# A change to a kernel

A Trainium2 kernel in Tile. Each change is traced through the code before it is run; then its result is given, and at the end why.

## The inputs

From the reference program:

~~~python
kernel_name = 'mk_adj_preln_d2_adj_512_5e125e'
~~~

The reference program's inputs, by name, type and shape:

~~~text
x: float32 [128, 128, 512]
adj: float32 [128, 128, 128]
L0_gnn_W1: float32 [1024, 512]
L0_gnn_b1: float32 [1024]
L0_gnn_gamma: float32 [1024]
L0_gnn_beta: float32 [1024]
L0_gnn_W2: float32 [512, 1024]
L0_gnn_b2: float32 [512]
L1_gnn_W: float32 [512, 1024]
~~~

## The kernel

This version passes the check below.

~~~python
from contextlib import ExitStack
import concourse.bass as bass
import concourse.tile as tile
from concourse import mybir
from concourse._compat import with_exitstack
FP = mybir.dt.float32
FR = mybir.dt.float32r
AF = mybir.ActivationFunctionType
ALU = mybir.AluOpType
AX = mybir.AxisListType
PSUM = bass.MemoryType.PSUM
DRAM = bass.MemoryType.DRAM
EPS_LN = 1e-5
EPS_DEG = 1e-6
TINY = 1.1754943508222875e-38
DOWN = 1.0 - 2.0**-13
ONE_UP = 1.0 + 2.0**-12
@with_exitstack
def gnn_kernel(
    ctx: ExitStack,
    tc: tile.TileContext,
    x: bass.AP,
    adj: bass.AP,
    w1t: bass.AP,
    b1: bass.AP,
    gamma: bass.AP,
    beta: bass.AP,
    w2t: bass.AP,
    b2: bass.AP,
    wt: bass.AP,
    out: bass.AP,
):
    nc = tc.nc
    N, C, D = x.shape
    DH = w1t.shape[1]
    P = 128
    B = 32
    Q = P // B
    KD, KH = D // P, DH // P
    assert C == P and D == 512 and DH == 2 * D
    ADD, SUB, MUL, MAX, AND = ALU.add, ALU.subtract, ALU.mult, ALU.max, ALU.bitwise_and
    copy = nc.scalar.activation
    HALVES = slice(0, 512), slice(512, 1024)
    const = ctx.enter_context(tc.tile_pool(name="const", bufs=1))
    left = ctx.enter_context(tc.tile_pool(name="left", bufs=1))
    pool = ctx.enter_context(tc.tile_pool(name="pool", bufs=1))
    dram = ctx.enter_context(tc.tile_pool(name="dram", bufs=3, space=DRAM))
    psum = ctx.enter_context(tc.tile_pool(name="psum", bufs=6, space=PSUM))
    def bank(name):
        return psum.tile([P, 512], FP, tag="w", name=name)
    def small_bank(name):
        return psum.tile([P, 512], FP, tag="n", name=name, bufs=2)
    b1_bc = const.tile([P, DH], FP, name="b1_bc")
    b2_bc = const.tile([P, D], FP, name="b2_bc")
    c0 = const.tile([P, D], FP, name="c0")
    gb = const.tile([P, 2, KH], FP, name="gb")
    eps = const.tile([P, 1], FP, name="eps")
    eps_root = const.tile([P, 1], FP, name="eps_root")
    nc.vector.memset(eps, EPS_LN)
    class Half:
        def __init__(self, name):
            self.name = name
            self.raw = const.tile([P, KD, 512], FP, tag=name + "d", name=name + "r")
            self.h, self.l = (const.tile([P, KD, 512], FP, tag=name + m, name=name + m).bitcast(FR)
                              for m in "hl")
            self.d = None
        def up(self, i, eng=nc.scalar):
            t = self.raw[:, 2 * i : 2 * i + 2]
            if eng is nc.scalar:
                copy(t, t, AF.Copy, scale=4096.0)
            else:
                eng.tensor_scalar(t, t, 4096.0, None, MUL)
        def high(self, i):
            c = slice(2 * i, 2 * i + 2)
            copy(self.h[:, c], self.raw[:, c], AF.Copy, scale=DOWN / 4096.0)
        def low(self, i):
            c = slice(2 * i, 2 * i + 2)
            nc.vector.scalar_tensor_tensor(self.l[:, c], self.h[:, c], -4096.0, self.raw[:, c], MUL, ADD)
        def rest(self, i, eng=nc.vector):
            if self.d is None:
                self.d = const.tile([P, KD, 512], FP, tag=self.name + "d", name=self.name + "d").bitcast(FR)
            c = slice(2 * i, 2 * i + 2)
            eng.tensor_tensor(self.d[:, c], self.l[:, c], self.h[:, c], SUB)
    w1, w2, w3 = ([Half(f"w{n}{i}") for i in range(2)] for n in (1, 2, 3))
    def load_w1(half, i):
        src = w1t.rearrange("(k p) h -> p k h", p=P)
        c = slice(2 * i, 2 * i + 2)
        nc.sync.dma_start(out=w1[half].raw[:, c], in_=src[:, c, HALVES[half]])
    def load_w2(half):
        src = w2t.rearrange("(j k a) o -> j a k o", j=Q, a=B)
        for j in range(Q):
            nc.sync.dma_start(out=w2[half].raw[B * j : B * (j + 1)],
                              in_=src[j, :, KD * half : KD * (half + 1)])
    def load_w3(half):
        src = wt.rearrange("(n j k a) o -> n j a k o", n=2, j=Q, a=B)
        for j in range(Q):
            nc.sync.dma_start(out=w3[half].raw[B * j : B * (j + 1)], in_=src[1 - half, j])
    def scale_w2(k, eng):
        t = w2[k // KD].raw[:, k % KD]
        if eng is nc.scalar:
            copy(t, t, AF.Copy, scale=vector_of(1, k))
        else:
            eng.tensor_scalar(t, t, vector_of(1, k), None, MUL)
    def load_bias(dst, src):
        nc.sync.dma_start(out=dst, in_=src.partition_broadcast(P))
    def load_affine():
        for j in range(Q):
            for i, v in enumerate((beta, gamma)):
                nc.gpsimd.dma_start(
                    out=gb[B * j : B * (j + 1), i].rearrange("a (l m) -> a l m", m=2),
                    in_=v.rearrange("(l a) (j m) -> j a l m", a=B, j=Q)[j])
        nc.gpsimd.tensor_scalar(gb[:, 1], gb[:, 1], 4096.0, None, MUL)
    def vector_of(i, k):
        c = 2 * (k % 4) + k // 4
        return gb[:, i, c : c + 1]
    BETA = []
    def beta_row(k):
        if not BETA:
            BETA.append(bank("pc"))
        nc.tensor.matmul(BETA[0], vector_of(0, k).to_broadcast([P, P]), w2[k // KD].raw[:, k % KD],
                         start=(k == 0), stop=(k == KH - 1))
    def beta_out():
        nc.vector.tensor_copy(c0, BETA[0])
    X, ADJ, ADJB, ANT = {}, {}, {}, {}
    def load_blocks(dst, src, queue=nc.sync):
        for j in range(Q):
            queue.dma_start(
                out=dst[B * j : B * (j + 1)].rearrange("b (i a) -> b i a", a=B),
                in_=src.rearrange("(i b) (j a) -> j b i a", b=B, a=B)[j],
            )
    def load_x(g):
        X[g] = pool.tile([P, D], FP, tag="x", name="x_t", bufs=6)
        nc.sync.dma_start(out=X[g], in_=x[g])
    def load_adj(g):
        ADJ[g] = pool.tile([P, P], FP, tag="adj", name="adj_t")
        nc.sync.dma_start(out=ADJ[g], in_=adj[g])
    def load_adjb(g, queue=nc.sync):
        ADJB[g] = pool.tile([P, P], FP, tag="adjb", name="adjb", bufs=2)
        load_blocks(ADJB[g], adj[g], queue)
    STATS = {}
    def sums(key, src, junk, width, func=AF.Identity):
        STATS[key] = t = pool.tile([P, 8], FP, tag=f"st{key[0]}", name="st", bufs=2)
        copy(junk, src, func, accum_out=t[:, 0:1])
        copy(t[:, 1:2], t[:, 0:1], AF.Copy, scale=-1.0 / width)
    def spread(key, src, junk, width):
        t = STATS[key]
        copy(junk, src, AF.Square, bias=t[:, 1:2], accum_out=t[:, 2:3])
        copy(t[:, 3:4], t[:, 2:3], AF.Sqrt, bias=eps, scale=1.0 / width)
    def scales(g, kind):
        t = STATS[kind, g]
        nc.vector.reciprocal(t[:, 4:5], t[:, 3:4])
        nc.vector.tensor_tensor(t[:, 5:6], t[:, 1:2], t[:, 4:5], MUL)
    def normalise(key, dst, src, func):
        t = STATS.pop(key)
        copy(dst, src, func, bias=t[:, 5:6], scale=t[:, 4:5])
    SB, HT, S, DN, H0, Z, PZ, SPLIT = ({} for _ in range(8))
    def mean_operator(g):
        a = ADJ.pop(g)
        deg = pool.tile([P, 1], FP, tag="deg", name="deg", bufs=2)
        nc.vector.tensor_reduce(deg, a, AX.X, ADD)
        nc.vector.tensor_scalar(deg, deg, EPS_DEG, 1.0 / 4096.0, MAX, MUL)
        nc.vector.reciprocal(deg, deg)
        nc.vector.tensor_scalar(a, a, deg, None, MUL)
        ADJ[g] = a
    def mean_out(g):
        ANT[g] = trip_out(ADJ.pop(g), "an")
    def mean_in(g):
        d = ANT[g]
        ANT[g] = pool.tile([P, P], FP, tag="anb", name="anb")
        load_blocks(ANT[g], d)
    def mean_transpose(g):
        anb = ANT[g]
        full = pool.tile([P, P], FP, tag="ant", name="ant")
        nc.vector.transpose(full, anb)
        parts = pool.tile([P, 3, P], FP, tag="anp", name="anp").bitcast(FR)
        ANT[g] = h, l, d = [parts[:, i] for i in range(3)]
        copy(h, full, AF.Copy, scale=DOWN / 4096.0)
        def rest():
            nc.vector.scalar_tensor_tensor(l, h, -4096.0, full, MUL, ADD)
            nc.vector.scalar_tensor_tensor(d, h, -4097.0, full, MUL, ADD)
        SPLIT["an", g] = rest
    def mean_rest(g):
        SPLIT.pop(("an", g))()
    def incidence(g):
        HT[g] = at = pool.tile([P, P], FP, tag="ht", name="adjt")
        nc.vector.transpose(at, ADJB.pop(g))
        SB[g] = sb = pool.tile([P, P + 1], FP, tag="sb", name="sb")
        nc.vector.tensor_copy(sb[:, P : P + 1], at[:, 0:1])
        nc.vector.tensor_scalar(at, at, 0.0, None, ALU.not_equal)
        cnt = pool.tile([P, 1], FP, tag="cnt", name="cnt", bufs=2)
        nc.vector.tensor_reduce(cnt, at, AX.X, ADD)
        nc.vector.tensor_scalar(cnt, cnt, 1.0, None, MAX)
        nc.vector.reciprocal(cnt, cnt)
        nc.vector.tensor_scalar(sb[:, :P], at, cnt, None, MUL)
    def node_matrix(g):
        ps = small_bank("ps_s")
        nc.tensor.matmul(ps[:, : P + 1], HT.pop(g), SB.pop(g), start=True, stop=True)
        s = pool.tile([P, P + 1], FP, tag="s", name="s", bufs=4)
        copy(s, ps[:, : P + 1], AF.Copy)
        S[g] = s[:, :P]
        DN[g] = s[:, P : P + 1]
    def node_scale(g):
        inv = pool.tile([P, 1], FP, tag="inv", name="inv", bufs=2)
        w = DN[g]
        nc.vector.tensor_scalar(inv, w, TINY, None, MAX)
        nc.vector.reciprocal(inv, inv)
        DN[g] = dn = pool.tile([P, 2], FP, tag="dinv", name="dinv", bufs=6)
        nc.vector.scalar_tensor_tensor(dn[:, 0:1], w, 0.0, inv, ALU.is_gt, MUL)
        nc.vector.tensor_scalar(dn[:, 1:2], dn[:, 0:1], ONE_UP, None, MUL)
    def x_sums(g, tag="B"):
        H0[g] = pool.tile([P, D], FP, tag=tag, name="h0")
        sums((1, g), X[g], H0[g], D)
        spread((1, g), X[g], H0[g], D)
    def x_norm(g):
        normalise((1, g), H0[g], X[g], AF.Relu)
    def residual(g, eng=nc.gpsimd):
        eng.tensor_tensor(X[g], X[g], H0[g], ADD)
        eng.tensor_tensor(X[g], X[g], b2_bc, ADD)
    def conv1_nodes(g):
        PZ[g] = z = small_bank("pz")
        for k in range(KD):
            nc.tensor.matmul(z[:, k * P : (k + 1) * P], H0[g][:, k * P : (k + 1) * P], S[g],
                             start=True, stop=True)
    def conv1_high(g, early=False):
        if early:
            z = [left.tile([P, KD, P], FP, tag=f"h{i}", name="z") for i in (1, 2, 3)]
        else:
            z = left.tile([P, 3, KD, P], FP, tag="z", name="z")
            z = [z[:, i] for i in range(3)]
        z = [v.bitcast(FR) for v in z]
        h, l, d = (v.rearrange("p k c -> p (k c)") for v in z)
        pz = PZ.pop(g)
        copy(h, pz, AF.Copy, scale=DOWN)
        Z[g] = [lambda k, v=v: v[:, k, :] for v in z]
        def low():
            nc.vector.tensor_tensor(l, pz, h, SUB)
        def rest():
            nc.vector.scalar_tensor_tensor(d, h, 2.0**-12, l, MUL, SUB)
        PZ[g] = low, rest
    def conv1_low(g):
        PZ[g][0]()
    def conv1_rest(g):
        PZ.pop(g)[1]()
    def product(left, halves, main, name):
        kk = KD * len(halves)
        def right(m, k):
            return getattr(halves[k // KD], "hld"[m])[:, k % KD, :]
        pm, pd = bank(name + "m"), bank(name + "d")
        for i in range(2):
            for k in range(kk):
                nc.tensor.matmul(pm, left[i](k), right(i, k), start=(i == 0 and k == 0),
                                 stop=(i == 1 and k == kk - 1))
        main(pm)
        for k in range(kk):
            nc.tensor.matmul(pd, left[2](k), right(2, k), start=(k == 0),
                             stop=(k == kk - 1), skip_group_check=True)
        return pd
    R, PR, NT, N_LEFT, G, PG, PY, H3, H3T, H_LEFT, GB, PB, OP = ({} for _ in range(13))
    def conv1_weights(g, half):
        PR[g, half] = product(Z[g], w1[half : half + 1], lambda pm: PY.update({(g, half): pm}), "r")
    def conv1_main(g, half):
        if half == 0:
            R[g] = pool.tile([P, DH], FP, tag="r", name="r")
        copy(R[g][:, HALVES[half]], PY.pop((g, half)), AF.Copy, scale=DN[g][:, 1:2])
    def conv1_out(g, half, eng=nc.gpsimd):
        cols = HALVES[half]
        r, dn = R[g][:, cols], DN[g]
        nc.vector.scalar_tensor_tensor(r, PR.pop((g, half)), dn[:, 0:1], r, MUL, ADD)
        eng.tensor_tensor(r, r, b1_bc[:, cols], ADD)
    def inner_sums(g):
        sums((2, g), R[g], R[g], DH, AF.Relu)
        spread((2, g), R[g], pool.tile([P, DH], mybir.dt.bfloat16, tag="junk", name="junk"), DH)
    def inner_norm(g):
        normalise((2, g), R[g], R[g], AF.Identity)
    def trip_out(src, name):
        d = dram.tile(list(src.shape), FP, tag=name + "d", name=name + "_scratch")
        nc.sync.dma_start(out=d, in_=src)
        return d
    def trip_in(d, tag, name):
        width = d.shape[1]
        t = (left if tag == "t2" else pool).tile([P, Q, width // P, B], FP, tag=tag, name=name + "b")
        for j in range(Q):
            nc.sync.dma_start(out=t[B * j : B * (j + 1)].rearrange("b i k a -> b i (k a)"),
                              in_=d.rearrange("(i b) (j e) -> j b i e", b=B, j=Q)[j])
        return t
    def turned(t, tag, name):
        nt = left.tile([P, t.shape[2], P], FP, tag=tag, name=name + "t")
        nc.vector.transpose(nt.rearrange("p k (i b) -> p k i b", b=B),
                            t.rearrange("p i k a -> p k i a"))
        return nt
    def inner_out(g):
        NT[g] = trip_out(R.pop(g), "n")
    def inner_in(g):
        NT[g] = trip_in(NT[g], "t2", "n")
    def split_high(key, a, tags):
        h, l, d = ([list(a.shape), FP, tag, key[0] + m] for tag, m in zip(tags, "hld"))
        def part(shape, dtype, tag, name):
            return left.tile(shape, dtype, tag=tag, name=name).bitcast(FR)
        h = part(*h)
        copy(h, a, AF.Copy, scale=DOWN)
        def low(eng=nc.gpsimd):
            SPLIT[key] = part(*l)
            eng.tensor_tensor(SPLIT[key], a, h, SUB)
        def rest():
            low = SPLIT.pop(key)
            t = part(*d)
            nc.vector.scalar_tensor_tensor(t, h, 2.0**-12, low, MUL, SUB)
            return [lambda k, v=v: v[:, k] for v in (h, low, t)] if len(a.shape) > 2 else (h, low, t)
        return low, rest
    def inner_turn(g):
        NT[g] = turned(NT[g], "t1", "n")
    def inner_high(g):
        NT[g] = split_high(("n", g), NT[g], ("t3", "t2", "t1"))
    def inner_low(g, *eng):
        NT[g][0](*eng)
    def inner_rest(g):
        N_LEFT[g] = NT.pop(g)[1]()
    def conv2_weights(g):
        PG[g] = product(N_LEFT.pop(g), w2, lambda pm: PY.update({g: pm}), "g")
    def conv2_main(g):
        G[g] = t = pool.tile([P, D], FP, tag="A", name="g")
        copy(t, PY.pop(g), AF.Copy, scale=ONE_UP)
    def conv2_weights_out(g):
        nc.vector.tensor_tensor(G[g], PG.pop(g), G[g], ADD)
    def conv2_bias(g, eng=nc.gpsimd):
        eng.tensor_tensor(G[g], G[g], c0, ADD)
    def conv2_nodes(g):
        PY[g] = py = small_bank("py")
        nc.tensor.matmul(py, S.pop(g), G.pop(g), start=True, stop=True)
    def conv2_out(g):
        nc.vector.scalar_tensor_tensor(X[g], PY.pop(g), DN.pop(g)[:, 0:1], X[g], MUL, ADD)
    def layer1_sums(g):
        H3[g] = pool.tile([P, D], FP, tag="A", name="h3")
        sums((3, g), X[g], H3[g], D)
    def layer1_spread(g):
        spread((3, g), X[g], H3[g], D)
    def layer1_norm(g):
        normalise((3, g), H3[g], X[g], AF.Relu)
    def layer1_trip_out(g):
        H3T[g] = trip_out(H3.pop(g), "h")
    def layer1_trip_in(g):
        H3T[g] = trip_in(H3T[g], "hbt", "h")
    def layer1_turn(g):
        H3T[g] = turned(H3T[g], "h1", "h")
    def layer1_high(g):
        H3T[g] = split_high(("h", g), H3T[g], ("h2", "h3", "h1"))
    def layer1_low(g):
        H3T[g][0](nc.vector)
    def layer1_rest(g):
        H_LEFT[g] = H3T.pop(g)[1]()
    def layer1_mean(g):
        GB[g] = t = pool.tile([P, D], FP, tag="junk", name="gb_t")
        PB[g] = product(H_LEFT[g], w3[:1],
                        lambda pm: copy(t, pm, AF.Copy, scale=ONE_UP), "b")
    def layer1_mean_out(g):
        nc.vector.tensor_tensor(GB[g], PB.pop(g), GB[g], ADD)
    def layer1_mean_high(g):
        GB[g] = split_high(("b", g), GB[g], ("h2", "h3", "h1"))
    def layer1_mean_low(g):
        GB[g][0]()
    def layer1_mean_rest(g):
        GB[g] = GB[g][1]()
    def layer1_self(g):
        OP[g] = product(H_LEFT.pop(g), w3[1:], lambda pm: PB.update({g: pm}), "a")
    def layer1_self_main(g):
        o = pool.tile([P, D], FP, tag="hbt", name="o")
        copy(o, PB.pop(g), AF.Copy, scale=ONE_UP)
        OP[g] = o, OP[g]
    def aggregate(g):
        for i, (left, right) in enumerate(zip(ANT.pop(g), GB.pop(g))):
            nc.tensor.matmul(OP[g] if i == 2 else PB[g], left, right, start=False, stop=i > 0,
                             skip_group_check=True)
    def finish(g):
        o, pd = OP.pop(g)
        nc.vector.tensor_tensor(o, pd, o, ADD)
        nc.vector.scalar_tensor_tensor(o, o, 0.0, X.pop(g), MAX, ADD)
        nc.sync.dma_start(out=out[g], in_=o)
    def step(s, extra={}, done=()):
        def do(f, g, *a):
            if 0 <= g < N and f not in done:
                f(g, *a)
            for x in extra.get(f.__name__ + "".join(map(str, a)), ()):
                x()
        do(mean_in, s - 3)
        do(load_adj, s - 2)
        do(layer1_turn, s - 3)
        do(layer1_self_main, s - 4)
        do(layer1_high, s - 3)
        do(conv2_bias, s - 2)
        do(layer1_low, s - 3)
        do(layer1_rest, s - 3)
        do(finish, s - 4)
        do(load_x, s + 2)
        do(conv1_weights, s, 0)
        do(conv1_main, s, 0)
        do(conv1_out, s, 0)
        do(conv1_weights, s, 1)
        do(conv1_main, s, 1)
        do(node_matrix, s + 1)
        do(conv1_out, s, 1)
        do(conv2_nodes, s - 2)
        do(conv2_out, s - 2)
        do(conv1_nodes, s + 1)
        do(conv1_high, s + 1)
        do(inner_turn, s - 1)
        do(layer1_sums, s - 2)
        do(inner_high, s - 1)
        do(inner_low, s - 1)
        do(layer1_spread, s - 2)
        do(scales, s - 2, 3)
        do(conv1_low, s + 1)
        do(node_scale, s + 1)
        do(conv1_rest, s + 1)
        do(x_sums, s + 2)
        do(layer1_norm, s - 2)
        do(layer1_trip_out, s - 2)
        do(scales, s + 2, 1)
        do(layer1_mean, s - 3)
        do(layer1_mean_out, s - 3)
        do(layer1_mean_high, s - 3)
        do(layer1_mean_low, s - 3)
        do(x_norm, s + 2)
        do(residual, s + 2)
        do(mean_transpose, s - 3)
        do(layer1_self, s - 3)
        do(inner_sums, s)
        do(inner_rest, s - 1)
        do(layer1_trip_in, s - 2)
        do(mean_rest, s - 3)
        do(layer1_mean_rest, s - 3)
        do(scales, s, 2)
        do(incidence, s + 2)
        do(mean_operator, s - 2)
        do(mean_out, s - 2)
        do(inner_norm, s)
        do(inner_out, s)
        do(conv2_weights, s - 1)
        do(aggregate, s - 3)
        do(load_adjb, s + 4)
        do(inner_in, s)
        do(conv2_main, s - 1)
        do(conv2_weights_out, s - 1)
    def head():
        copy(eps_root, eps, AF.Sqrt)
        load_x(0)
        load_adjb(0, nc.scalar)
        for half in range(2):
            for i in range(2):
                load_w1(half, i)
        load_affine()
        load_x(1)
        load_adjb(1)
        load_bias(b1_bc, b1)
        for half in range(2):
            load_w2(half)
        load_bias(b2_bc, b2)
        load_x(2)
        load_adjb(2)
        load_adj(0)
        x_sums(0)
        w1[0].up(0)
        w1[0].high(0)
        scales(0, 1)
        x_norm(0)
        w1[0].up(1)
        w1[0].high(1)
        incidence(0)
        w1[0].low(0)
        node_matrix(0)
        node_scale(0)
        conv1_nodes(0)
        w1[0].low(1)
        w1[1].up(0)
        w1[1].high(0)
        w1[0].rest(0)
        conv1_high(0)
        conv1_low(0)
        conv1_rest(0)
        w1[0].rest(1)
        w1[1].up(1)
        w1[1].high(1)
        w1[1].low(0)
        x_sums(1, "A")
        scales(1, 1)
        w1[1].low(1)
        incidence(1)
        x_norm(1)
        conv1_weights(0, 0)
        conv1_main(0, 0)
        for k in range(2):
            beta_row(k)
            scale_w2(k, nc.scalar)
        w1[1].rest(0)
        w1[1].rest(1)
        node_matrix(1)
        node_scale(1)
        conv1_nodes(1)
        conv1_weights(0, 1)
        conv1_high(1, True)
        conv1_low(1)
        conv1_rest(1)
        conv1_main(0, 1)
        for k in range(2, 4):
            beta_row(k)
        conv1_weights(1, 0)
        conv1_out(0, 0, nc.vector)
        for k in range(2, 4):
            scale_w2(k, nc.vector)
        for i in range(2):
            w2[0].high(i)
        conv1_out(0, 1, nc.vector)
        load_adjb(3)
        load_w3(0)
        load_w3(1)
        for k in range(4, 8):
            beta_row(k)
        conv1_weights(1, 1)
        inner_sums(0)
        w2[0].low(0)
        w2[0].low(1)
        residual(0)
        for k in range(4, 6):
            scale_w2(k, nc.vector)
        scales(0, 2)
        inner_norm(0)
        inner_out(0)
        for k in range(6, 8):
            scale_w2(k, nc.vector)
        incidence(2)
        x_sums(2)
        scales(2, 1)
        w2[1].high(0)
        w2[1].low(0)
        x_norm(2)
        node_matrix(2)
        node_scale(2)
        conv1_nodes(2)
        w2[1].high(1)
        w2[1].low(1)
        conv1_high(2)
        conv1_low(2)
        conv1_rest(2)
        conv1_main(1, 0)
        conv1_main(1, 1)
        beta_out()
        inner_in(0)
        load_x(3)
        load_adjb(4)
        load_x(4)
        load_adjb(5)
        inner_turn(0)
        inner_high(0)
        w3[0].up(0)
        w3[0].high(0)
        conv1_out(1, 0, nc.vector)
        inner_low(0, nc.vector)
        conv1_out(1, 1, nc.vector)
        conv1_weights(2, 0)
        conv1_weights(2, 1)
        for i in range(2):
            w2[0].rest(i)
        residual(1)
        inner_sums(1)
        w2[1].rest(0)
        scales(1, 2)
        inner_norm(1)
        inner_out(1)
        w3[0].up(1)
        w3[0].high(1)
        w2[1].rest(1)
        inner_rest(0)
        conv2_weights(0)
        residual(2)
        incidence(3)
        x_sums(3)
        scales(3, 1)
        x_norm(3)
        node_matrix(3)
        node_scale(3)
        conv1_nodes(3)
        conv2_main(0)
        conv2_weights_out(0)
        conv2_bias(0, nc.vector)
        conv2_nodes(0)
        conv1_high(3, True)
        conv1_main(2, 0)
        conv1_main(2, 1)
        conv1_low(3)
        conv1_rest(3)
        conv1_weights(3, 0)
        conv1_weights(3, 1)
        inner_in(1)
        conv2_out(0)
        conv1_out(2, 0, nc.vector)
        layer1_sums(0)
        layer1_spread(0)
        inner_turn(1)
        conv1_out(2, 1, nc.vector)
        inner_high(1)
        scales(0, 3)
        inner_low(1, nc.vector)
        layer1_norm(0)
        layer1_trip_out(0)
        w3[0].low(0)
        w3[1].up(0)
        w3[1].high(0)
        inner_rest(1)
        conv2_weights(1)
        inner_sums(2)
        w3[0].low(1)
        scales(2, 2)
        conv2_main(1)
        inner_norm(2)
        conv2_weights_out(1)
        conv2_bias(1, nc.vector)
        conv2_nodes(1)
        conv2_out(1)
        inner_out(2)
        layer1_trip_in(0)
        mean_operator(0)
        mean_out(0)
        w3[1].low(0)
        w3[1].up(1)
        w3[1].high(1)
        w3[1].low(1)
        residual(3)
        incidence(4)
        layer1_turn(0)
        layer1_high(0)
        layer1_low(0)
        layer1_rest(0)
        w3[0].rest(0)
        w3[0].rest(1)
        inner_in(2)
        w3[1].rest(0)
        w3[1].rest(1)
        load_adjb(6)
        x_sums(4)
        scales(4, 1)
        x_norm(4)
        residual(4)
    with tc.manual_schedule():
        head()
        step(3, done=(conv1_weights, conv2_bias, conv2_nodes, conv2_out,
                      layer1_turn, layer1_high, layer1_low, layer1_rest))
        for s in range(4, N + 4):
            step(s)
_OUT = ((128, 128, 512), "float32")
def kernel(x, adj, L0_gnn_W1, L0_gnn_b1, L0_gnn_gamma, L0_gnn_beta, L0_gnn_W2, L0_gnn_b2, L1_gnn_W):
    import numpy as np
    import concourse.bacc as bacc
    from concourse.bass_utils import run_bass_kernel_spmd
    given = {
        "x": np.asarray(x),
        "adj": np.asarray(adj),
        "w1t": np.asarray(L0_gnn_W1).T,
        "b1": np.asarray(L0_gnn_b1),
        "gamma": np.asarray(L0_gnn_gamma).reshape(-1, 128).T,
        "beta": np.asarray(L0_gnn_beta).reshape(-1, 128).T,
        "w2t": np.asarray(L0_gnn_W2).T,
        "b2": np.asarray(L0_gnn_b2),
        "wt": np.asarray(L1_gnn_W).T,
    }
    nc = bacc.Bacc("TRN2", target_bir_lowering=False, num_devices=1)
    arrays, args = {}, []
    for name, a in given.items():
        a = np.ascontiguousarray(a)
        arrays[f"in_{name}_dram"] = a
        args.append(nc.dram_tensor(f"in_{name}_dram", a.shape, mybir.dt.from_np(a.dtype), kind="ExternalInput").ap())
    shape, dtype = _OUT
    args.append(nc.dram_tensor("out_dram", shape, mybir.dt.from_np(np.dtype(dtype)), kind="ExternalOutput").ap())
    with tile.TileContext(nc) as tc:
        gnn_kernel(tc, *args)
    r = run_bass_kernel_spmd(nc, [arrays], core_ids=[0])
    return r.results[0]["out_dram"]
~~~

## The check

Each version is built for the chip and then run in the instruction-level simulator with its race detector on. The run must end, and the outputs must be finite and agree with the reference within bounds. A version can fail by a data race, a semaphore race, a deadlock, NaN or inf, wrong values, a read of memory that it has not written, or a refusal by the build. The simulator fills memory that was never written with NaN and refuses most reads of bytes that still belong to an earlier tile. Tile gives a tile its slot at its first write; tiles of one tag take their slots in the order in which the code first writes them, while other ready work may be reordered; a deadlock over slots is found when the kernel is built.

## Change 1, to the kernel above

~~~diff
--- before.py
+++ after.py
@@ -349,7 +349,7 @@
     def layer1_rest(g):
         H_LEFT[g] = H3T.pop(g)[1]()
     def layer1_mean(g):
-        GB[g] = t = pool.tile([P, D], FP, tag="junk", name="gb_t")
+        GB[g] = t = pool.tile([P, D], FP, tag="hbt", name="gb_t")
         PB[g] = product(H_LEFT[g], w3[:1],
                         lambda pm: copy(t, pm, AF.Copy, scale=ONE_UP), "b")
     def layer1_mean_out(g):
@@ -363,7 +363,7 @@
     def layer1_self(g):
         OP[g] = product(H_LEFT.pop(g), w3[1:], lambda pm: PB.update({g: pm}), "a")
     def layer1_self_main(g):
-        o = pool.tile([P, D], FP, tag="hbt", name="o")
+        o = pool.tile([P, D], FP, tag="junk", name="o")
         copy(o, PB.pop(g), AF.Copy, scale=ONE_UP)
         OP[g] = o, OP[g]
     def aggregate(g):
@@ -381,8 +381,6 @@
                 f(g, *a)
             for x in extra.get(f.__name__ + "".join(map(str, a)), ()):
                 x()
-        do(mean_in, s - 3)
-        do(load_adj, s - 2)
         do(layer1_turn, s - 3)
         do(layer1_self_main, s - 4)
         do(layer1_high, s - 3)
@@ -406,34 +404,36 @@
         do(layer1_sums, s - 2)
         do(inner_high, s - 1)
         do(inner_low, s - 1)
+        do(mean_operator, s - 3)
+        do(mean_out, s - 3)
+        do(mean_in, s - 3)
+        do(load_adj, s - 2)
+        do(layer1_mean, s - 3)
         do(layer1_spread, s - 2)
+        do(conv1_low, s + 1)
+        do(conv1_rest, s + 1)
         do(scales, s - 2, 3)
-        do(conv1_low, s + 1)
-        do(node_scale, s + 1)
-        do(conv1_rest, s + 1)
-        do(x_sums, s + 2)
+        do(inner_sums, s)
+        do(layer1_mean_out, s - 3)
         do(layer1_norm, s - 2)
         do(layer1_trip_out, s - 2)
-        do(scales, s + 2, 1)
-        do(layer1_mean, s - 3)
-        do(layer1_mean_out, s - 3)
         do(layer1_mean_high, s - 3)
         do(layer1_mean_low, s - 3)
+        do(inner_rest, s - 1)
+        do(node_scale, s + 1)
+        do(scales, s, 2)
+        do(mean_transpose, s - 3)
+        do(inner_norm, s)
+        do(inner_out, s)
+        do(layer1_trip_in, s - 2)
+        do(mean_rest, s - 3)
+        do(x_sums, s + 2)
+        do(layer1_mean_rest, s - 3)
+        do(incidence, s + 2)
+        do(scales, s + 2, 1)
         do(x_norm, s + 2)
         do(residual, s + 2)
-        do(mean_transpose, s - 3)
         do(layer1_self, s - 3)
-        do(inner_sums, s)
-        do(inner_rest, s - 1)
-        do(layer1_trip_in, s - 2)
-        do(mean_rest, s - 3)
-        do(layer1_mean_rest, s - 3)
-        do(scales, s, 2)
-        do(incidence, s + 2)
-        do(mean_operator, s - 2)
-        do(mean_out, s - 2)
-        do(inner_norm, s)
-        do(inner_out, s)
         do(conv2_weights, s - 1)
         do(aggregate, s - 3)
         do(load_adjb, s + 4)
@@ -617,8 +617,6 @@
         conv2_out(1)
         inner_out(2)
         layer1_trip_in(0)
-        mean_operator(0)
-        mean_out(0)
         w3[1].low(0)
         w3[1].up(1)
         w3[1].high(1)
~~~

### Trace

**1. Hunks in order.**
- `gb_t` moves from tag `junk` to `hbt`, and `o` from `hbt` to `junk`. Both tags are in `pool` with bufs=1.
- `mean_in(s-3)` and `load_adj(s-2)` leave the head of `step`.
- The middle of `step` is reordered. `mean_operator` and `mean_out` change index from s-2 to s-3 and now stand before `mean_in` (tags adj, deg, anb, DRAM `and`). `layer1_mean`, `conv1_low/rest`, `inner_sums` and `inner_rest` come earlier; `node_scale`, `x_sums`, `x_norm` and `layer1_self` come later.
- `head` loses `mean_operator(0)` and `mean_out(0)`.

**2. Sizes.** `gb_t` and `o` are 512·4 = 2048 bytes. The bf16 `junk` is 1024·2 = 2048, and the `hbt` trip tile is 4·4·32·4 = 2048. The swap adds no space.

**3. Does `hbt` overlap two lives?** In step 3, `layer1_turn(0)` in `head` has already read the trip tile. `layer1_mean(0)` then writes `gb_t`; `layer1_mean_out`, `layer1_mean_high` and `layer1_mean_low` use it; only then does `layer1_trip_in(1)` write the tag. In step 4, `layer1_turn(1)` reads that tile before `layer1_mean(1)`. `layer1_mean_rest` reads h and low, not `gb_t`. The uses are disjoint.

**4. Does `junk` overlap?** In step 4, `layer1_self_main(0)` writes `o`, and `finish(0)` reads it and starts the store. `inner_sums(4)` comes later and waits for the store through the slot release. The previous owner, from `inner_sums(3)`, had its only access in that Square activation. `finish` depends on nothing after `inner_sums`, so no cycle forms.

**5. Adjacency indices.** `head` runs `load_adj(0)`. Step 3 runs `mean_operator(0)`, `mean_out(0)`, `mean_in(0)`, `load_adj(1)`. Step 4 runs `mean_operator(1)` on ADJ[1]. Step 130 handles g=127, and `load_adj(128)` is skipped; step 131 has g=128 and skips. Every pop has its key. The single adj slot is popped by `mean_out` before `load_adj` refills it.

**6. Is the DRAM trip ordered?** `mean_in` now follows `mean_out` at once on the sync queue. The Trainium skill's DMA page says that one queue does not order a read after an earlier DMA's write. The scratch is a `dram.tile`, so the tracked dependency supplies the completion wait. `anb` (bufs=1) was last read by the previous step's `mean_transpose`.

**7. h1, h2, h3: can the new order deadlock?** `layer1_mean_high` and `layer1_mean_low` write h2 and h3, and now `layer1_mean_rest` writes h1, all in code before `layer1_self` reads H_LEFT. Each write waits for the tensor-engine reads of `layer1_self(s-3)`. What does that product wait for? Its left and right operands were made earlier. Its banks: conv1 half 0 takes A,B; half 1 C,D; mean E,F; self A,B, freed by `conv1_main(s,0)` and `conv1_out(s,0)`, both far ahead of the blocked instructions. The tensor queue has nothing between mean and self. Scalar at `layer1_mean_high`, GpSimd at `layer1_mean_low` and vector at `layer1_mean_rest` therefore wait without a cycle. The h1 case adds the same kind of edge; slot release counts all accessors, including those later in code.

**8. Sync queue.** `layer1_trip_in(s-2)` waits for `layer1_mean_low`, hence for self. Self needs no DMA behind it. `mean_in` is ahead of it, so `mean_transpose` can proceed. `inner_out(s)` is also ahead and needs `scales(s,2)` and `inner_norm(s)`, both before any vector wait on self. Closed.

**9. Other banks.** `conv2_weights` takes C,D after half 1 drains; next step's half 0 takes E,F, which `layer1_mean` and `layer1_mean_out` freed. Next step's half 1 can take A,B after `layer1_self_main` and `finish`, or C,D after `conv2_weights_out`. The small bank `pz` is released by `conv1_low`, now earlier.

**10. Remaining moves.** `inner_rest` follows `inner_low` and precedes `conv2_weights`; its t1 write waits for `inner_high` and `inner_low`, which have been issued. `inner_sums(s)` follows both `conv1_out` calls. `node_scale(s+1)` follows `node_matrix`, and `conv1_main` needs it only next step. `x_sums(s+2)` reuses B after `conv1_nodes(s+1)`. `incidence(s+2)` reuses ht and sb after `node_matrix(s+1)`, and pops adjb before `load_adjb(s+4)`. Tag A still goes h3, `layer1_trip_out`, then `conv2_main`.

**11. Arithmetic.** Each function body keeps its operands, and `aggregate` still follows `layer1_self`, `layer1_mean_rest` and `mean_rest`, so accumulation into PB and OP is unchanged.

**12. Weighing.** No fault was found. The riskiest new access is the h1 write of `layer1_mean_rest` ahead of `layer1_self`. It is closed by `do(layer1_self, s - 3)` depending only on earlier work while the slot release holds the write back. The forecast is a pass.

Verdict before the run: it passes the check (chance of passing: 86 in 100).

### Result

The version passed the check.

## Why change 1 passed

A near version deadlocked:

~~~text
DeadlockException: Deadlock detected!
Tile adj_t_717 (needed by I-718, InstDMACopy from kernel.py::136) is waiting for a slot of tag 'adj' of pool 'pool' (bufs=1); all of that tag's slots are held by adj_t_141.
If the tiles on a line above must be live at the same time, raise bufs= for their tag or give some of them another tag.
  line 670, in kernel: with tile.TileContext(nc) as tc:
~~~

From that version to this one:

~~~diff
--- before.py
+++ after.py
@@ -390,5 +390,4 @@
         do(finish, s - 4)
         do(load_x, s + 2)
-        do(load_adj, s - 2)
         do(conv1_weights, s, 0)
         do(conv1_main, s, 0)
@@ -409,4 +408,5 @@
         do(mean_out, s - 3)
         do(mean_in, s - 3)
+        do(load_adj, s - 2)
         do(layer1_mean, s - 3)
         do(layer1_spread, s - 2)
~~~

The easiest place to break is tag `adj`: `load_adj` gives no `bufs`, so the pool's `bufs=1` applies. The change delays `mean_operator` and `mean_out` from `s - 2` to `s - 3` and drops both calls for graph 0 from `head`. Tile 0, loaded in `head`, is thus still needed when step 3 starts. The new order is `mean_operator(s - 3)`, `mean_out(s - 3)`, `mean_in(s - 3)`, then `load_adj(s - 2)`. Every reader of the old tile stands before the first write of the next one, so the slot comes free.

The near version differs only in having `do(load_adj, s - 2)` after `do(load_x, s + 2)`, before those readers. Its message says that `adj_t_717` waits for the one slot held by `adj_t_141`, likely graphs 1 and 0. `mean_out` copies with `nc.sync.dma_start`, the queue on which `load_adj` waits, so the release stands behind the waiting load. The slot count and holder come from the message, the queue and order from the code; that `manual_schedule` keeps this order is likely.

Another wait, that of `layer1_mean_rest`, whose h1 write now stands in the code before `layer1_self` reads the old h1, holds up the vector queue. `layer1_self` needs operands and banks supplied by earlier work.

The trace in hindsight. The forecast was right. Step 5 decided it: it ran graphs 0 and 1 and found that `mean_out` pops the single adj tile "before `load_adj` refills it", which is exactly what the near version lacks. It did not spell out the sync queue cycle that the opposite order makes. Steps 3 and 4 hold for the tag swap, and step 7 for the h tags. Step 8 leaves out that `inner_norm(s)` runs on scalar behind `layer1_mean_high`, which also waits for `layer1_self`; this closes the same way, as self needs nothing behind it. The pass settles the open slot doubts on `hbt`, `junk`, h1 and the banks for the build and simulator only; a chip was not run.

To carry over. When a reorder delays the readers of a `bufs=1` tile by a step, check that the next tile's load stands after the last of them, above all where that last reader is a DMA on the same queue as the load.
